# A change to a kernel

A Trainium2 kernel in raw Bass. Each change is traced through the code before it is run; then its result is given, and at the end why.

## The inputs

The reference program's inputs, by name, type and shape:

~~~text
L0_attn_x: float32 [8, 256, 128]
L0_attn_gamma: float32 [1, 1, 128]
L0_attn_beta: float32 [1, 1, 128]
L0_attn_w_qkv: float32 [128, 384]
L0_attn_w_out: float32 [128, 128]
L0_attn_b_out: float32 [128]
L0_ffn_Wr: float32 [8, 128]
L0_ffn_br: float32 [8]
L0_ffn_W1: float32 [8, 512, 128]
L0_ffn_b1: float32 [8, 512]
L0_ffn_W2: float32 [8, 128, 512]
L0_ffn_b2: float32 [8, 128]
L0_ffn_ln_w: float32 [128]
L0_ffn_ln_b: float32 [128]
L0_c: float32 [8, 128]
L0_wmod: float32 [128, 768]
L1_attn_weight_qkv: float32 [128, 384]
L1_attn_out_w: float32 [128, 128]
L1_attn_out_b: float32 [128]
L1_ffn_rW: float32 [128, 8]
L1_ffn_rb: float32 [8]
L1_ffn_W1: float32 [8, 128, 512]
L1_ffn_b1: float32 [8, 512]
L1_ffn_W2: float32 [8, 512, 128]
L1_ffn_b2: float32 [8, 128]
L1_ffn_sW1: float32 [2, 128, 512]
L1_ffn_sb1: float32 [2, 512]
L1_ffn_sW2: float32 [2, 512, 128]
L1_ffn_sb2: float32 [2, 128]
L1_c: float32 [8, 128]
L1_wmod: float32 [128, 768]
~~~

## The kernel

This version passes the check below. Parts that the changes do not touch are left out, as marked.

~~~python
from contextlib import ExitStack
import concourse.bass as bass
from concourse import mybir
F32 = mybir.dt.float32
F16 = mybir.dt.float16
I32 = mybir.dt.int32
U32 = mybir.dt.uint32
ALU = mybir.AluOpType
ACT = mybir.ActivationFunctionType
AX_X = mybir.AxisListType.X
PE = mybir.EngineType.PE
SCALAR = mybir.EngineType.Activation
P = 128
D = 128
B = 8
N = 256
GB = 2
G = B // GB
T = GB * N
TT = T // P
F = 512
FC = F // P
NE = 8
NSH = 2
NW = 2 * NE + NSH
DH = 32
BAND = D // 4
WSCALE = 64.0
LN_EPS, LN_EPS_FFN = 1e-5, 1e-12
HT = 2 * TT
NB = (2 * HT * P + NE * (P - 1)) // P
SLOTS = NB * P
CH = 4
SIZES = (1, 3, 4, 4, 4, 4, 3)
NCH = len(SIZES)
CHUNK = [k for k, n in enumerate(SIZES) for _ in range(n)]
PLACE = [b for n in SIZES for b in range(n)]
STG = 3
GR = 3
LEAD = 4
ROWS0 = ("ca1", "sa", "ga", "gab", "cb1", "sb", "gblw", "gblb")
ROWS1 = ("ga", "gab", "cb1", "sb", "gb")
NR0, NR1 = len(ROWS0), len(ROWS1)
PLAN = (
    (-4, 0, "b2_high, x_stats 0 0, late_rows, x_stats 0 1, x_rstd 0 0, gate_rows, late_sa, x_rstd 0 1, "
            "late_mods, split_hi 0, split_hi 1, split_hi 2, rows_store0, modulate_tok 0 0, modulate_tok 0 1, "
            "h_stats 0 0, h_stats 0 1, h_rstd 0 0, late_ca, h_rstd 0 1, normalise 0 0, normalise 0 1, "
            "turn_hn 0 0, gate_rows1, turned_hn 0 0, turn_hn 0 1, keys 0 0, turned_hn 0 1, values 0 0, "
            "keys 0 1, rows_store1, values 0 1, key_max 0 0, base 0 0, exp_keys 0 0, copy_v 0 0, "
            "turn_keys 0 0, copy_e 0 0, key_sums 0 0, key_max 0 1, context 0 0, base 0 1, exp_keys 0 1, "
            "copy_v 0 1, turn_keys 0 1, copy_e 0 1, key_sums 0 1, mask_context 0 0, context 0 1, split_lo 0, "
            "split_lo 1, next_weights 0, context_out 0 0, mask_context 0 1, next_weights 1, scale_context 0 0, "
            "context_out 0 1, split_lo 2, query_context 0 0, scale_context 0 1, next_weights 2, copy_qctx 0 0, "
            "query_context 0 1, split_hi 3, project 0 0, copy_qctx 0 1, split_lo 3, split_hi 4, project 0 1, "
            "add_att 0 0, next_weights 3, split_lo 4, split_hi 5, add_att 0 1, next_weights 4, x2_stats 0 0, "
            "x2_stats 0 1, x2_rstd 0 0, split_hi 6, split_lo 5, split_hi 7, x2_rstd 0 1, modulate2 0 0, "
# ... lines 57 to 291 left out
def build(nc, dram, out):
    with ExitStack() as ctx:
        def sb(name, shape, dt=F32):
            return ctx.enter_context(nc.sbuf_tensor(name, shape, dt))
        def ps(name):
            return ctx.enter_context(nc.psum_tensor(name, [P, T], F32))
        sems = {}
        def sem(name):
            if name not in sems:
                sems[name] = ctx.enter_context(nc.semaphore(name))
            return sems[name]
# ... lines 303 to 314 left out
        X = sb("X", [P, B * N // P, D])
# ... lines 316 to 334 left out
        iota8 = sb("iota8", [P, NE])
        iotab = sb("iotab", [P, NB])
        iotar = sb("iotar", [P, P])
        spare = sb("spare", [P, NB])
        tokens = sb("tokens", [P, 2, HT])
        ones8 = sb("ones8", [P, NE])
# ... lines 341 to 358 left out
        hrow = sb("hrow", [P, 2, HT, D + 2])
        xrow = sb("xrow", [P, 2 * CH, D + 2])
        xsT = sb("xsT", [P, 2, CH * 2 * P], F16)
        g32 = sb("g32", [P, GR, T])
        ysb = sb("ysb", [P, 2 * CH, D])
        yg = sb("yg", [P, 2, 2, TT, D])
        topf = sb("topf", [P, HT, 2])
        gap = sb("gap", [P, HT])
        th = sb("th", [P, HT])
        wt = sb("wt", [P, 3, CH])
        second = sb("second", [P, 2, NB])
        hot = sb("hot", [P, 2, HT, NE])
        sel = sb("sel", [P, HT, NE], F16)
# ... lines 372 to 380 left out
        block_f = sb("block_f", [P, 2 * HT])
        eidf = sb("eidf", [P, NB])
        eid = sb("eid", [P, 2, NB + 1], I32)
        x_raw = sb("x_raw", [P, NB], U32)
        x_at = sb("x_at", [P, 2, NB], U32)
        y_at = sb("y_at", [P, 2, NB], U32)
        bank = [[ps(f"pA{p}{k}") for k in range(2)] for p in range(2)]
        pH = [ps(f"pH{i}") for i in range(2)]
        pT = ps("pT")
        pY = ps("pY")
        rows_dram = nc.dram_tensor("rows_dram", [B, (NR0 + NR1) * D], F32, kind="Internal").ap()
        xtok = [[nc.dram_tensor(f"xtok{l}{h}", [HT * P, D + 2], F32, kind="Internal").ap() for h in range(2)] for l in range(2)]
        ytok = [[nc.dram_tensor(f"ytok{l}{h}", [1 + 2 * HT * P + SLOTS, D], F32, kind="Internal").ap() for h in range(2)]
# ... lines 394 to 423 left out
        started = flat(bufq[0], 2 * HT * NE, [2 * HT, NE])
        past = flat(bufq[0], 4 * HT * NE, [NB, NE])
        in_col = flat(bufq[0], T, [2 * HT, NB], F16)
        lg = flat(bufq[0], 704, [HT, NE])
        top = flat(bufq[0], 768, [HT, 8])
# ... lines 429 to 432 left out
        hsplit = hs_flat.bitcast(F16).rearrange("p (h t d) -> p h t d", h=2, t=HT)
        xs = xs_flat.bitcast(F16).rearrange("p (c d) -> p c d", c=2 * CH)
        ones16 = ones1[:, 0:1].broadcast_to([P, P])
        pT16 = pT[:, :].bitcast(F16)
# ... lines 437 to 440 left out
        def tiles(g):
            return slice(g * TT, (g + 1) * TT)
        def in_half(g):
            return slice((g % 2) * TT, (g % 2 + 1) * TT)
        def kind(l, name):
            return (ROWS1 if l else ROWS0).index(name)
        def row(l, g, name, t):
            return rows[:, g // 2, (g % 2) * GB + t * GB // TT, kind(l, name), :].unsqueeze(1)
        def rowg(l, g, name):
            r = rows[:, g // 2, (g % 2) * GB:(g % 2 + 1) * GB, kind(l, name), :]
            return r.unsqueeze(2).broadcast_to([P, GB, TT // GB, D])
        def rowb(l, g, name):
            return rows[:, g // 2, (g % 2) * GB:(g % 2 + 1) * GB, kind(l, name), :]
        def by_batch(a):
            return a.rearrange("p (b t) d -> p b t d", b=GB)
        def col(which, g, j):
            return cols[:, which, g * GB + j:g * GB + j + 1]
        def bt(a, j):
            return a[:, j * N:(j + 1) * N]
        def tc(a, t):
            return a[:, t * P:(t + 1) * P]
        def b1(w, c):
            return 4 + w * FC + c
        def nth(l, g):
            return l * G + g + 1
        units = []
        for l in range(2):
            for h in range(2):
                shared = [("shared", g, c) for g in (2 * h, 2 * h + 1) for c in range(NSH * FC)] if l else []
                blocks = [("block", l, h, i) for i in range(NB)]
                if l and h:
                    units += shared[:LEAD]
                    rest = shared[LEAD:]
                    for i in range(NB):
                        units += blocks[i:i + 1] + rest[i * len(rest) // NB:(i + 1) * len(rest) // NB]
                else:
                    units += shared + blocks
        at_unit = {u: n for n, u in enumerate(units)}
        def unit_of(l, h, i):
            return at_unit[("block", l, h, i)]
        first = {(l, h): unit_of(l, h, 0) for l in range(2) for h in range(2)}
        def nth_half(l, h):
            return l * 2 + h + 1
        def chunk_no(l, h, i):
            return (l * 2 + h) * NCH + CHUNK[i]
        def chunk_end(ck):
            lh, k = divmod(ck, NCH)
            return unit_of(lh // 2, lh % 2, sum(SIZES[:k + 1]) - 1)
        def in_chunk(i):
            return SIZES[CHUNK[i]]
        def starts_chunk(i):
            return PLACE[i] == 0
        def ends_chunk(i):
            return PLACE[i] == in_chunk(i) - 1
        def y_done(ck):
            return 16 * sum(SIZES[c % NCH] for c in range(ck % 2, ck + 1, 2))
        def mod_bank(k):
            return (pT, pY)[k]
        def row_bank(b):
            return pH[b // 2 % 2]
        def acc(g):
            return bank[0][g % 2] if g // 2 else pY
        def acc_t(g):
            return bank[1][g % 2] if g // 2 else pT
        def rows_sem(l, g):
            return sem(f"rows_in{l}{g // 2}")
        def whole_program(steps):
            def do(name, *args):
                if name in steps:
                    steps[name](*args)
# ... lines 511 to 513 left out
            def at(u, place):
                for call in plan.get((u, place), ()):
                    do(*call)
            do("setup")
            last = len(units)
            for u in range(min(u for u, _ in plan), max(u for u, _ in plan) + 1):
                if 0 <= u + 2 < last and units[u + 2][0] == "block" and starts_chunk(units[u + 2][3]):
                    do("turn_x", *units[u + 2][1:])
                    do("turned_x", *units[u + 2][1:])
                at(u, 0)
                if 0 <= u < last:
                    do("up_" + units[u][0], u, *units[u][1:])
                    do("gelu_" + units[u][0], u, *units[u][1:])
                at(u, 1)
                if 0 <= u - 2 < last:
                    what = units[u - 2]
                    do("down_" + what[0], u - 2, *what[1:])
                    if what[0] == "block" and ends_chunk(what[3]):
                        do("keep_y", u - 2, *what[1:])
                    elif what[0] == "shared" and what[2] == NSH * FC - 1:
                        do("shared_cols", u - 2, what[1])
                at(u, 2)
                if 0 <= u - 4 < last and units[u - 4][0] == "shared" and units[u - 4][2] == NSH * FC - 1:
                    do("shared_turn", units[u - 4][1])
                    do("shared_add", units[u - 4][1])
                at(u, 3)
            do("finish")
        block = ctx.enter_context(nc.Block())
        @block.sync
        def _(sp):
            def w1_load(n):
                if n >= STG:
                    sp.wait_ge(sem("w1_lo"), n - STG + 1)
                sp.dma_start(stage[:, n % STG, :], dram["w1"][n]).then_inc(sem(f"w1_in{n % STG}"), 16)
            def w2_load(n):
                sp.dma_start(w2[:, n, :], dram["w2"][n]).then_inc(sem(f"w2_in{n // NE}"), 16)
            def rows_load(l, h):
                lo, at, n = (NR0, 0, NR1) if l else (2, 2, NR0 - 2)
                src = rows_dram[h * 2 * GB:(h + 1) * 2 * GB, lo * D:(lo + n) * D].partition_broadcast(P)
                dst = rows[:, h, :, at:at + n, :].rearrange("p b r d -> p b (r d)")
                sp.dma_start(dst, src).then_inc(sem(f"rows_in{l}{h}"), 16)
# ... lines 555 to 575 left out
            def rows_store0():
                sp.wait_ge(sem("rows_made0"), 1)
                sp.dma_start(rows_dram[:, 2 * D:NR0 * D], rowc[:, 2:NR0, :].rearrange("b r d -> b (r d)")
                             ).then_inc(sem("rows_out0"), 16)
                sp.wait_ge(sem("rows_out0"), 16)
                for h in range(2):
                    rows_load(0, h)
            def rows_store1():
                sp.wait_ge(sem("rows_made1"), 1)
                sp.dma_start(rows_dram[:, NR0 * D:(NR0 + NR1) * D],
                             rowc1.rearrange("b r d -> b (r d)")).then_inc(sem("rows_out1"), 16)
            def next_weights(n):
                if n + STG < NW:
                    w1_load(n + STG)
                if n >= NE:
                    w2_load(n)
            def x_rows(l, g):
                h = g // 2
                sp.wait_ge(sem("pw"), nth_half(l, h))
                dst = xtok[l][h].rearrange("(p t) d -> p t d", t=HT)[:, in_half(g), :]
                sp.dma_start(dst, hrow[:, h, in_half(g), :]).then_inc(sem(f"x_rows{l}{h}"), 16)
            def next_rows(h):
                sp.wait_ge(sem("rows_out1"), 16)
                sp.wait_ge(sem("route"), nth_half(0, h))
                rows_load(1, h)
            def y_load(l, g):
                p, h = g % 2, g // 2
                if p == 0:
                    for ck in (chunk_no(l, h, NB - 1) - 1, chunk_no(l, h, NB - 1)):
                        sp.wait_ge(sem(f"y_out{ck % 2}"), y_done(ck))
                if l == 1 and h == 0:
                    sp.wait_ge(sem("x_ffn"), 2 + p + 1)
                elif l == 0 and h:
                    sp.wait_ge(sem("x_ffn"), p + 1)
                elif l and h:
                    sp.wait_ge(sem("x_out"), p + 1)
                for k in range(2):
# ... lines 613 to 615 left out
            def out_store(l, g):
                if l:
                    sp.wait_ge(sem("x_out"), g + 1)
                    sp.dma_start(out[:, tiles(g), :], X[:, tiles(g), :]).then_inc(sem("out_done"), 16)
            def finish():
                sp.wait_ge(sem("out_done"), 16 * G)
            whole_program({"setup": setup, "rows_store0": rows_store0, "rows_store1": rows_store1, "next_weights": next_weights, "x_rows": x_rows, "next_rows": next_rows, "y_load": y_load,
                           "out_store": out_store, "finish": finish})
        @block.tensor
        def _(pe):
            def mm(o, w, x, start=True, stop=True):
                return nc.tensor.matmul(o, w, x, start=start, stop=stop)
            def transposes(o, src, done):
                for t in range(TT):
                    last = nc.tensor.transpose(tc(o, t), src(t), ident[:, :])
                last.then_inc(done, 1)
            def rows_of(h):
                for n in range(2 * GB):
                    b = 2 * GB * h + n
                    last = mm(row_bank(b)[:, b % 2 * 2 * D:(b % 2 + 1) * 2 * D],
                              silu[:, b:b + 1].broadcast_to([P, P]), wmod[0][:, 0:2 * D])
                last.then_inc(sem("sa_ready"), 1)
            def mods(l):
                pe.wait_ge(sem(f"modin_in{l + 1}"), 16)
                for k in range(2):
                    last = mm(mod_bank(k)[0:B, 0:3 * D], silu[:, l * B:(l + 1) * B], wmod[l][:, k * 3 * D:(k + 1) * 3 * D])
                last.then_inc(sem("mod_ready"), 1)
            def setup():
                pe.wait_ge(sem("modin_in0"), 16)
                pe.wait_ge(sem("silu"), 1)
                rows_of(0)
                mods(0)
                pe.wait_ge(sem("consts"), 1)
                pe.wait_ge(sem("att0_in"), 16)
            def late_rows():
                pe.wait_ge(sem("sa_made"), 1)
                pe.wait_ge(sem("ca_made"), 1)
                rows_of(1)
            def late_mods():
                pe.wait_ge(sem("rows_made0"), 1)
                mods(1)
                for n, k in enumerate((0, 1, 5)):
                    last = mm(pY[:, 3 * D + n * B:3 * D + (n + 1) * B], wmod[1][:, k * D:(k + 1) * D], silu[:, B:2 * B])
                last.then_inc(sem("mod_cols"), 1)
            def turn_hn(l, g):
                pe.wait_ge(sem("hn"), nth(l, g))
                transposes(bank[g % 2][0], lambda t: hn[g % 2][:, t, :], sem("hn_turned"))
            def keys(l, g):
                pe.wait_ge(sem("hnT"), nth(l, g))
                mm(bank[g % 2][1][:, :], wk, hnT[g % 2][:, :]).then_inc(sem("k_ready"), 1)
            def values(l, g):
                for t in range(TT):
                    last = mm(tc(bank[g % 2][0], t), tc(hnT[g % 2], t), wv)
                last.then_inc(sem("v_ready"), 1)
            def turn_keys(l, g):
                pe.wait_ge(sem("exp_done"), nth(l, g))
                transposes(bank[g % 2][1], lambda t: tc(eT[g % 2], t), sem("e_turned"))
            def context(l, g):
                p = g % 2
                pe.wait_ge(sem("e_tok"), nth(l, g))
                pe.wait_ge(sem("v_tok"), nth(l, g))
                for b in range(GB):
                    for t in range(TT // GB):
                        n = b * TT // GB + t
                        last = mm(tc(bank[p][0], b), tc(v_tok[p], n), tc(e_tok[p], n), start=(t == 0),
                                  stop=(t == TT // GB - 1))
                last.then_inc(sem("ctx_ready"), 1)
            def context_out(l, g):
                pe.wait_ge(sem("ctxm"), nth(l, g))
                for b in range(GB):
                    last = mm(tc(bank[g % 2][1], b), ctxm[g % 2][:, b, :], wout)
                last.then_inc(sem("ctxw_ready"), 1)
            def query_context(l, g):
                pe.wait_ge(sem("ctxw"), nth(l, g))
                mm(bank[g % 2][0][:, 0:GB * D], wqT, ctxw[g % 2].rearrange("p b d -> p (b d)")).then_inc(sem("qctx_ready"), 1)
# ... lines 691 to 702 left out
            def turn_h(l, g):
                pe.wait_ge(sem("h2_tok"), nth(l, g))
                transposes(bank[g % 2][0], lambda t: hn[g % 2][:, t, :], sem("h_turned"))
            def logits(l, g):
                p = g % 2
                pe.wait_ge(sem("hT"), nth(l, g))
                for t in range(TT):
                    last = mm(bank[p][1][:, t * NE:(t + 1) * NE], tc(hT[p], t), wr[l])
                last.then_inc(sem("logits"), 1)
# ... lines 712 to 724 left out
            def invert(l, h):
                pe.wait_ge(sem("placed"), nth_half(l, h))
                n = 2 * HT
                for kt in range(n):
                    last = mm(bank[1][1][:, 192:192 + NB], in_row[:, kt, :], in_col[:, kt, :], start=(kt == 0), stop=(kt == n - 1))
                last.then_inc(sem("inverted"), 1)
            def bands(n):
# ... lines 732 to 765 left out
            def scores(l, g):
                p = g % 2
                pe.wait_ge(sem("v_tok"), nth(l, g))
                pe.wait_ge(sem("k_done"), g + 1)
                for t in range(TT):
                    b, j = divmod(t, TT // GB)
                    last = mm(bt(bank[p][b], j), tc(qT[p], t), bt(kT[p], b))
                last.then_inc(sem("scores"), 1)
            def turn_prob(l, g):
                p = g % 2
                pe.wait_ge(sem("exp_done"), nth(l, g))
                for b in range(GB):
                    for k in range(2):
                        for j in range(2):
                            last = nc.tensor.transpose(tc(bank[p][b], 2 * k + j), tc(prob[p][:, 2 * b + j, :], k), ident[:, :])
                last.then_inc(sem("prob_turned"), 1)
            def mix(l, g):
                p = g % 2
                pe.wait_ge(sem("probT_s"), g + 1)
                pe.wait_ge(sem("probT_v"), g + 1)
                for b in range(GB):
                    for k in range(2):
                        last = mm(bt(bank[p][0], b), tc(v_tok[p], 2 * b + k), probT[p][:, b, k, :], start=(k == 0), stop=(k == 1))
                last.then_inc(sem("mix_ready"), 1)
            expert = {}
            def load_eid(l, h):
                pe.wait_ge(sem("eid"), l * 2 + h + 1)
                if l == 0 and h == 0:
                    pe.wait_ge(sem("w1_lo"), NE)
                    pe.wait_ge(sem("w2_in0"), 16 * NE)
                    pe.wait_ge(sem("b2_made"), 1)
                    pe.wait_ge(sem("pick_made"), 1)
                expert[(l, h)] = nc.values_load_multi_w_load_instructions(
                    eid[0:1, h, 0:NB], engines=[PE], min_val=0, max_val=NE - 1,
                    skip_runtime_bounds_check_because="the vector engine clamps it to the last expert")[1]
            turned = {"shared": 0, "chunks": 0}
            def turn_x(l, h, i):
                ck = chunk_no(l, h, i)
                pe.wait_ge(sem(f"xs_in{ck % 2}"), y_done(ck))
                if ck:
                    pe.wait_ge(sem("xsT"), ck)
# ... lines 807 to 809 left out
                if turned["shared"]:
                    pe.wait_ge(sem("shared_done"), turned["shared"])
                for b in range(in_chunk(i)):
                    for k in range(2):
                        last = nc.tensor.transpose(tc(pT16, 2 * b + k), tc(xs[:, ck % 2 * CH + b, 0:2 * D], k), ident16[:, :])
                last.then_inc(sem("turned"), 1)
                turned["chunks"] += 1
            def up_block(u, l, h, i):
                ck = chunk_no(l, h, i)
                if starts_chunk(i):
                    pe.wait_ge(sem("xsT"), ck + 1)
                if u >= 2:
                    pe.wait_ge(sem("gelu"), u - 1)
                e = expert[(l, h)][i] + l * NE
                x = xsT[:, ck % 2, PLACE[i] * 2 * P:(PLACE[i] + 1) * 2 * P]
                for c in range(FC):
                    o, w = tc(pH[u % 2], c), slice(c * P, (c + 1) * P)
                    mm(o, w1[:, bass.ds(e, 1), 0, w], tc(x, 0), stop=False)
                    mm(o, w1[:, bass.ds(e, 1), 0, w], tc(x, 1), start=False, stop=False)
                    last = mm(o, w1[:, bass.ds(e, 1), 1, w], tc(x, 0), start=False)
                last.then_inc(sem("up"), 1)
            def down_block(u, l, h, i):
                ck = chunk_no(l, h, i)
                pe.wait_ge(sem("gelu"), u + 1)
                if starts_chunk(i) and ck:
                    pe.wait_ge(sem("y_kept"), ck)
                if i == 0 and l and h == 0:
                    pe.wait_ge(sem("sT"), 2)
                e = expert[(l, h)][i] + l * NE
                o = tc(pY, PLACE[i])
                for c in range(FC):
                    mm(o, tc(g32[:, u % GR, :], c), w2[:, bass.ds(e, 1), c * P:(c + 1) * P], start=(c == 0), stop=False)
                mm(o, pick[:, bass.ds(e, 1), :], b2r[:, :], start=False).then_inc(sem("down"), 1)
            def up_shared(u, g, c8):
                s, c = divmod(c8, FC)
                if g == 0 and c8 == 0:
                    pe.wait_ge(sem("w1_lo"), NW)
                    pe.wait_ge(sem("w2_in1"), 16 * NE)
                    pe.wait_ge(sem("w2_in2"), 16 * NSH)
                if c8 == 0:
                    pe.wait_ge(sem("xT"), g + 1)
                pe.wait_ge(sem("gelu"), u - 1)
                o, w = pH[u % 2][:, :], slice(c * P, (c + 1) * P)
                x = xT[g % 2]
                mm(o, w1[:, 2 * NE + s, 0, w], x[:, 0, :], stop=False)
                mm(o, w1[:, 2 * NE + s, 0, w], x[:, 1, :], start=False, stop=False)
                mm(o, w1[:, 2 * NE + s, 1, w], x[:, 0, :], start=False).then_inc(sem("up"), 1)
            def down_shared(u, g, c8):
                s, c = divmod(c8, FC)
                pe.wait_ge(sem("gelu"), u + 1)
                if c8 == 0 and g == 0:
                    pe.wait_ge(sem("y_kept"), 2 * NCH)
                if c8 == 0 and g == 1:
                    pe.wait_ge(sem("sT"), 1)
                mm(acc(g)[:, :], w2[:, 2 * NE + s, c * P:(c + 1) * P], g32[:, u % GR, :], start=(c8 == 0),
                   stop=(c8 == NSH * FC - 1)).then_inc(sem("down"), 1)
            def shared_turn(g):
                pe.wait_ge(sem("sT"), g + 1)
                if g < 2:
                    pe.wait_ge(sem("xsT"), turned["chunks"])
                    turned["shared"] = g + 1
                else:
                    pe.wait_ge(sem("x_at"), 4)
                transposes(acc_t(g), lambda t: tc(sT[g % 2], t), sem("s_turned"))
            whole_program({
                "setup": setup, "late_rows": late_rows, "late_mods": late_mods, "turn_hn": turn_hn, "keys": keys, "values": values, "turn_keys": turn_keys,
                "context": context, "context_out": context_out, "query_context": query_context, "project": project,
# ... lines 877 to 880 left out
                "up_shared": up_shared, "down_shared": down_shared, "shared_turn": shared_turn})
        @block.scalar
        def _(act):
            S = nc.scalar
            def rows_from(h):
                act.wait_ge(sem("sa_ready"), h + 1)
                src = row_bank(4 * h)[:, :].rearrange("p (b k d) -> p b k d", b=2, k=2)
                S.activation(rows[:, h, 0:2, 1, :], src[:, :, 0, :], ACT.Copy)
                S.activation(rows[:, h, 0:2, 0, :], src[:, :, 1, :], ACT.Copy, bias=1.0).then_inc(sem("sa_made"), 1)
            def setup():
                act.wait_ge(sem("modin_in0"), 16)
                S.activation(sig[:, :], modin[:, 0:2 * B], ACT.Exp, scale=-1.0).then_inc(sem("exp_c"), 1)
                rows_from(0)
            def late_sa():
                rows_from(1)
            def b2_high():
                act.wait_ge(sem("consts"), 1)
                act.wait_ge(sem("b2_in0"), 16)
                S.activation(b2r[0:2 * NE, :], b2t[0:2 * NE, :], ACT.Copy)
                act.wait_ge(sem("b2_in1"), 16)
                S.activation(b2r[BAND:BAND + 2 * NE, :], b2t[BAND:BAND + 2 * NE, :], ACT.Copy).then_inc(sem("b2_hi"), 1)
# ... lines 902 to 922 left out
            def exp_keys(l, g):
                p = g % 2
                act.wait_ge(sem("negmax"), nth(l, g))
                for b in range(GB):
                    last = S.activation(bt(eT[p], b), bt(bank[p][1], b), ACT.Exp, bias=negmax[p][:, b:b + 1],
                                        accum_out=esum[p][:, b:b + 1])
                last.then_inc(sem("exp_done"), 1)
            def copy_v(l, g):
                if l:
                    act.wait_ge(sem("sum_ready2"), g + 1)
                else:
                    act.wait_ge(sem("v_ready"), nth(l, g))
                S.activation(v_tok[g % 2][:, :], bank[g % 2][0][:, :], ACT.Copy).then_inc(sem("v_tok"), 1)
            def copy_e(l, g):
                act.wait_ge(sem("e_turned"), nth(l, g))
                S.activation(e_tok[g % 2], bank[g % 2][1][:, :], ACT.Copy).then_inc(sem("e_tok"), 1)
            def copy_h(l, g):
                p = g % 2
                act.wait_ge(sem("h_turned"), nth(l, g))
                last = S.activation(hT[p], bank[p][0][:, :], ACT.Copy)
                if l:
                    if g >= 2:
                        act.wait_ge(sem("s_turned"), g - 1)
                    last = S.activation(xT[p][:, 0, :], bank[p][0][:, :], ACT.Copy)
                last.then_inc(sem("hT"), 1)
            def route_tanh(l, h):
                act.wait_ge(sem("gap"), nth_half(l, h))
                S.activation(th[:, :], gap[:, :], ACT.Tanh, scale=0.5).then_inc(sem("th"), 1)
            def low_bands(n):
                def step(l, g):
                    p = g % 2
                    act.wait_ge(sem(f"bands_ready{n}"), g + 1)
                    S.activation(low[p][:, 0, :], bank[p][0][:, :], ACT.Copy)
                    S.activation(low[p][:, 1, :], bank[p][1][:, :], ACT.Copy).then_inc(sem(f"low{n}"), 1)
                return step
            def exp_scores(l, g):
                p = g % 2
                act.wait_ge(sem("negmax"), nth(l, g))
                for t in range(TT):
                    b, j = divmod(t, TT // GB)
                    last = S.activation(prob[p][:, t, :], bt(bank[p][b], j), ACT.Exp, bias=negmax[p][:, t:t + 1],
                                        accum_out=esum[p][:, t:t + 1])
                last.then_inc(sem("exp_done"), 1)
            def copy_prob(l, g):
                p = g % 2
                act.wait_ge(sem("prob_turned"), g + 1)
                S.activation(probT[p][:, 0, :, :].rearrange("p k n -> p (k n)"), bank[p][0][:, :], ACT.Copy
                             ).then_inc(sem("probT_s"), 1)
            def copy_mix(l, g):
                act.wait_ge(sem("mix_ready"), g + 1)
                S.activation(yT[g % 2][:, :], bank[g % 2][0][:, :], ACT.Copy).then_inc(sem("yT"), 1)
            expert = {}
            def load_eid_act(l, h):
                act.wait_ge(sem("eid"), l * 2 + h + 1)
                expert[(l, h)] = nc.values_load_multi_w_load_instructions(
                    eid[0:1, h, 0:NB], engines=[SCALAR], min_val=0, max_val=NE - 1,
                    skip_runtime_bounds_check_because="the vector engine clamps it to the last expert")[1]
            def gelu_block(u, l, h, i):
                act.wait_ge(sem("up"), u + 1)
                if u >= GR:
                    act.wait_ge(sem("down"), u - GR + 1)
                e = expert[(l, h)][i]
                for c in range(FC):
                    last = S.activation(tc(g32[:, u % GR, :], c), tc(pH[u % 2], c), ACT.Gelu,
                                        bias=vecs[:, bass.ds(e * FC + b1(l * NE, c), 1)], scale=1.0 / WSCALE)
                last.then_inc(sem("gelu"), 1)
            def gelu_shared(u, g, c8):
                act.wait_ge(sem("up"), u + 1)
                act.wait_ge(sem("down"), u - GR + 1)
                n = b1(2 * NE + c8 // FC, c8 % FC)
                S.activation(g32[:, u % GR, :], pH[u % 2][:, :], ACT.Gelu, bias=vecs[:, n:n + 1],
                             scale=1.0 / WSCALE).then_inc(sem("gelu"), 1)
            def shared_cols(u, g):
                p = g % 2
                act.wait_ge(sem("down"), u + 1)
                for j in range(GB):
                    last = S.activation(bt(sT[p], j), bt(acc(g), j), ACT.Identity, bias=col(3, g, j), scale=col(2, g, j))
                last.then_inc(sem("sT"), 1)
            whole_program({
# ... lines 1002 to 1004 left out
                "load_eid_act": load_eid_act, "gelu_block": gelu_block, "gelu_shared": gelu_shared, "shared_cols": shared_cols})
        @block.vector
        def _(dve):
            V = nc.vector
            chain = [0]
            def link(ins):
                chain[0] += 1
                ins.then_inc(sem("vector_chain"), 1)
                dve.wait_ge(sem("vector_chain"), chain[0])
            def stats(src, p, done):
                for t in range(TT):
                    last = V.bn_stats(st6[p][:, t, :], src(t))
                link(last)
                for t in range(TT):
                    last = V.bn_aggr(mv[p][:, t, :], st6[p][:, t, :])
                last.then_inc(sem(done), 1)
            def rows_from(h):
                dve.wait_ge(sem("sa_ready"), h + 1)
                src = row_bank(4 * h + 2)[:, :].rearrange("p (b k d) -> p b k d", b=2, k=2)
                V.tensor_scalar(rows[:, h, 2:4, 0, :], src[:, :, 1, :], 1.0, None, ALU.add)
                V.tensor_copy(rows[:, h, 2:4, 1, :], src[:, :, 0, :]).then_inc(sem("ca_made"), 1)
            def gates(l):
# ... lines 1027 to 1032 left out
                for n, g in enumerate((modr[:, 2, :], modr[:, 5, :])):
                    V.tensor_scalar(signr[:, 2 * l + n, :], g, 0.0, 2.0, ALU.is_ge, ALU.mult)
                    last = V.tensor_scalar(magr[:, 2 * l + n, :], g, -1.0, None, ALU.mult)
                link(last)
                for n, g in enumerate((modr[:, 2, :], modr[:, 5, :])):
# ... lines 1038 to 1042 left out
                if l == 0:
                    dve.wait_ge(sem("bvec_in"), 16)
                    V.tensor_copy(rowc[:, 2, :], signr[:, 0, :])
                    V.tensor_tensor(rowc[:, 3, :], signr[:, 0, :], bvec[:, 0, :], ALU.mult)
                    V.tensor_scalar(rowc[:, 4, :], modr[:, 4, :], 1.0, None, ALU.add)
                    V.tensor_copy(rowc[:, 5, :], modr[:, 3, :])
                    V.tensor_tensor(rowc[:, 6, :], signr[:, 1, :], bvec[:, 1, :], ALU.mult)
# ... lines 1050 to 1056 left out
            def setup():
                dve.wait_ge(sem("exp_c"), 1)
                link(V.tensor_scalar(sig[:, :], sig[:, :], 1.0, None, ALU.add))
                link(V.reciprocal(sig[:, :], sig[:, :]))
                V.tensor_tensor(silu[:, :], sig[:, :], modin[:, 0:2 * B], ALU.mult).then_inc(sem("silu"), 1)
                rows_from(0)
            def gate_rows():
                gates(0)
                dve.wait_ge(sem("b2_hi"), 1)
                V.tensor_tensor(b2r[BAND:BAND + 2 * NE, :], b2t[BAND:BAND + 2 * NE, :], b2r[BAND:BAND + 2 * NE, :],
                                ALU.subtract).then_inc(sem("b2_made"), 1)
            def late_ca():
                rows_from(1)
            def gate_rows1():
# ... lines 1071 to 1083 left out
                link(V.tensor_scalar(sb2[:, 0:1], sb2[:, 1:2], 1.0 / NSH, None, ALU.mult))
                V.tensor_scalar(cols[:, 3, :], gate, sb2[:, 0:1], None, ALU.mult).then_inc(sem("cols_made"), 1)
            def split_lo(n):
                dve.wait_ge(sem("w1_hi"), n + 1)
                V.scalar_tensor_tensor(out=w1[:, n, 1, :], in0=stage[:, n % STG, :], scalar=WSCALE, in1=w1[:, n, 0, :],
                                       op0=ALU.mult, op1=ALU.subtract).then_inc(sem("w1_lo"), 1)
            def x_stats(l, g):
                if l or g >= 2:
                    dve.wait_ge(sem("logits"), nth(l, g) - 2)
                if l:
                    dve.wait_ge(sem("x_ffn"), g + 1)
                else:
                    dve.wait_ge(sem(f"x_in{g // 2}"), 16)
                stats(lambda t: X[:, g * TT + t, :], g % 2, "x_mv")
# ... lines 1098 to 1108 left out
            def modulate_tok(l, g):
                dve.wait_ge(sem("x_rstd"), nth(l, g))
                dve.wait_ge(sem("sa_made"), g // 2 + 1)
                dve.wait_ge(sem("ca_made"), g // 2 + 1)
                modulate(l, g, h_tok[g % 2], "ca1", "sa", "h_tok")
            def h_stats(l, g):
                dve.wait_ge(sem("h_tok"), nth(l, g))
                stats(lambda t: h_tok[g % 2][:, t, :], g % 2, "h_mv")
# ... lines 1117 to 1126 left out
            def key_max(l, g):
                p = g % 2
                dve.wait_ge(sem("k_ready"), nth(l, g))
                V.tensor_reduce(negmax[p][:, 0:GB], bank[p][1][:, :].rearrange("p (b n) -> p b n", b=GB), AX_X, ALU.max,
                                negate=True).then_inc(sem("negmax"), 1)
            def key_sums(l, g):
                p = g % 2
                dve.wait_ge(sem("exp_done"), nth(l, g))
                link(V.reciprocal(rsum[p][:, 0:GB], esum[p][:, 0:GB]))
                V.tensor_scalar(rsum_s[p][:, 0:GB], rsum[p][:, 0:GB], float(DH) ** -0.5, None,
                                ALU.mult).then_inc(sem("rsum_s"), 1)
            def mask_context(l, g):
                p = g % 2
                dve.wait_ge(sem("ctx_ready"), nth(l, g))
                dve.wait_ge(sem("consts"), 1)
                V.tensor_tensor(ctxm[p], bank[p][0][:, 0:GB * D].rearrange("p (b d) -> p b d", d=D),
                                heads[:, :].unsqueeze(1).broadcast_to([P, GB, D]), ALU.mult).then_inc(sem("ctxm"), 1)
            def scale_context(l, g):
                p = g % 2
                dve.wait_ge(sem("ctxw_ready"), nth(l, g))
                dve.wait_ge(sem("rsum_s"), nth(l, g))
                for b in range(GB):
                    last = V.tensor_scalar(ctxw[p][:, b, :], tc(bank[p][1], b), rsum_s[p][:, b:b + 1], None, ALU.mult)
                last.then_inc(sem("ctxw"), 1)
            def copy_qctx(l, g):
                p = g % 2
                dve.wait_ge(sem("qctx_ready"), nth(l, g))
                V.tensor_tensor(qctx[p], bank[p][0][:, 0:GB * D].rearrange("p (b d) -> p b d", d=D), rowb(l, g, "ga"),
                                ALU.mult).then_inc(sem("qctx"), 1)
# ... lines 1156 to 1179 left out
            def x_gblb(l, g):
                if l == 0:
                    x = by_batch(X[:, tiles(g), :])
                    dve.wait_ge(sem("h2_tok"), nth(l, g))
                    V.tensor_tensor(x, x, rowg(l, g, "gblb"), ALU.add).then_inc(sem("x_gblb"), 1)
            def gate_w(l, g):
                dve.wait_ge(sem("hn_turned"), nth(l, g))
                dve.wait_ge(sem("outw_in"), 16)
                V.tensor_tensor(outwb[g % 2], outwT[:, :].unsqueeze(1).broadcast_to([P, GB, D]), rowb(l, g, "ga"),
                                ALU.mult).then_inc(sem("outwb"), 1)
            def cast_h(l, g):
                dve.wait_ge(sem("hnT"), nth(l, g))
                V.tensor_copy(h16[g % 2], hnT[g % 2][:, :]).then_inc(sem("h16"), 1)
            def copy_q(l, g):
                dve.wait_ge(sem("sum_ready0"), g + 1)
                V.tensor_scalar(qT[g % 2], bank[g % 2][0][:, :], float(D) ** -0.5, None, ALU.mult).then_inc(sem("q_done"), 1)
            def copy_k(l, g):
                dve.wait_ge(sem("sum_ready1"), g + 1)
                V.tensor_copy(kT[g % 2], bank[g % 2][0][:, :]).then_inc(sem("k_done"), 1)
            def score_max(l, g):
                p = g % 2
                dve.wait_ge(sem("scores"), g + 1)
                for b in range(GB):
                    last = V.tensor_reduce(negmax[p][:, 2 * b:2 * b + 2], bank[p][b][:, :].rearrange("p (j n) -> p j n", j=2),
                                           AX_X, ALU.max, negate=True)
                last.then_inc(sem("negmax"), 1)
            def score_sums(l, g):
                dve.wait_ge(sem("exp_done"), nth(l, g))
                V.reciprocal(rsum[g % 2][:, :], esum[g % 2][:, :]).then_inc(sem("rsum"), 1)
            def copy_prob_v(l, g):
                p = g % 2
                dve.wait_ge(sem("prob_turned"), g + 1)
                V.tensor_copy(probT[p][:, 1, :, :].rearrange("p k n -> p (k n)"), bank[p][1][:, :]).then_inc(sem("probT_v"), 1)
            def x2_stats(l, g):
                dve.wait_ge(sem("x_att"), nth(l, g))
                stats(lambda t: X[:, g * TT + t, :], g % 2, "x2_mv")
            def modulate2(l, g):
                p = g % 2
                dve.wait_ge(sem("x2_rstd"), nth(l, g))
                dve.wait_ge(rows_sem(l, g), 16)
                modulate(l, g, hn[p], "cb1", "sb", "h2_tok")
# ... lines 1221 to 1230 left out
            def split_xt(l, g):
                if l:
                    p = g % 2
                    dve.wait_ge(sem("hT"), nth(l, g))
                    V.tensor_tensor(xT[p][:, 1, :], hT[p], xT[p][:, 0, :], ALU.subtract).then_inc(sem("xT"), 1)
# ... lines 1236 to 1257 left out
            def route_weights(l, h):
                dve.wait_ge(sem("th"), nth_half(l, h))
                p0, drop = (hrow[:, h, :, D + k:D + k + 1].rearrange("p t k -> p (t k)") for k in range(2))
                if l:
                    dve.wait_ge(sem(f"x_rows0{h}"), 32)
                else:
                    dve.wait_ge(sem(f"rows_out{h}"), 16)
                V.tensor_scalar(p0, th[:, :], 0.5, 0.5, ALU.mult, ALU.add)
                V.tensor_scalar(drop, th[:, :], -1.0, None, ALU.mult).then_inc(sem("pw"), 1)
            def place(l, h):
                o = bank[1][1]
# ... lines 1269 to 1271 left out
                V.tensor_tensor(ranked[:, :, :].rearrange("p (k t) e -> p k (t e)", k=2), hots,
                                o[:, 64:64 + HT * NE].unsqueeze(1).broadcast_to([P, 2, HT * NE]), ALU.mult)
                link(V.tensor_scalar(nb_raw[:, :], o[:, 128:128 + NE], float(P - 1), None, ALU.add))
                V.tensor_reduce(rank_f[:, :], ranked[:, :, :], AX_X, ALU.add)
                link(V.tensor_scalar(nb[:, :], nb_raw[:, :], 7, None, ALU.arith_shift_right))
                V.tensor_copy(rank_i[:, :], rank_f[:, :])
                link(V.tensor_tensor_scan(out=ends[:, :], data0=ones8[:, :], data1=nb[:, :], initial=0.0,
                                          op0=ALU.mult, op1=ALU.add))
                V.tensor_scalar(in_block[:, :], rank_i[:, :], P - 1, None, ALU.bitwise_and)
                link(V.tensor_scalar(block_i[:, :], rank_i[:, :], 7, None, ALU.arith_shift_right))
                V.tensor_tensor(in_row[:, :, :], iotar[:, :].unsqueeze(1).broadcast_to([P, n, P]),
                                in_block[:, :].unsqueeze(2).broadcast_to([P, n, P]), ALU.is_equal)
                link(V.tensor_tensor(starts[:, :], ends[:, :], nb[:, :], ALU.subtract))
                V.tensor_tensor(past[:, :, :], ends[:, :].unsqueeze(1).broadcast_to([P, NB, NE]),
                                iotab[:, :].unsqueeze(2).broadcast_to([P, NB, NE]), ALU.is_le)
                link(V.tensor_tensor(started[:, :, :].rearrange("p (k t) e -> p k (t e)", k=2).rearrange(
                                         "p k (t e) -> p (k t) e", e=NE),
# ... lines 1289 to 1291 left out
                link(V.tensor_reduce(first_b[:, :], started[:, :, :], AX_X, ALU.add))
                V.tensor_scalar(eid[:, h, 0:NB], eidf[:, :], float(NE - 1), None, ALU.min).then_inc(sem("eid"), 1)
                link(V.tensor_tensor(block_f[:, :], first_b[:, :], block_i[:, :], ALU.add))
                link(V.tensor_tensor(in_col[:, :, :], iotab[:, :].unsqueeze(1).broadcast_to([P, n, NB]),
                                     block_f[:, :].unsqueeze(2).broadcast_to([P, n, NB]), ALU.is_equal))
                V.tensor_tensor(in_col[:, :, :], in_col[:, :, :],
                                tokens[:, :, :].rearrange("p k t -> p (k t)").unsqueeze(2).broadcast_to([P, n, NB]),
                                ALU.mult).then_inc(sem("placed"), 1)
            def indices(l, h):
                o = bank[1][1][:, 192:192 + NB]
                dve.wait_ge(sem("inverted"), nth_half(l, h))
                V.tensor_scalar(x_raw[:, :], o, float(HT * P - 1), None, ALU.add)
                V.tensor_scalar(second[:, h, :], o, float(HT * P), None, ALU.is_gt)
                link(V.scalar_tensor_tensor(out=eidf[:, :], in0=o, scalar=0.0, in1=spare[:, :], op0=ALU.is_equal, op1=ALU.mult))
                V.tensor_tensor(y_at[:, h, :], eidf[:, :], o, ALU.add)
                V.tensor_scalar(x_at[:, h, :], x_raw[:, :], HT * P - 1, None, ALU.bitwise_and).then_inc(sem("x_at"), 1)
            def turned_x(l, h, i):
                ck = chunk_no(l, h, i)
                size = in_chunk(i) * 2 * P
                dve.wait_ge(sem("turned"), ck + 1)
                if ck >= 2:
                    dve.wait_ge(sem("up"), chunk_end(ck - 2) + 1)
                n = in_chunk(i)
                c0 = ck % 2 * CH
                p0, drop = (xrow[:, c0:c0 + n, D + k:D + k + 1].rearrange("p c k -> p (c k)") for k in range(2))
                if ck >= 3:
                    dve.wait_ge(sem("y_kept"), ck - 2)
                w = wt[:, ck % 3, 0:n]
                link(V.tensor_tensor(w, drop, second[:, h, i:i + n], ALU.mult))
                V.tensor_tensor(w, w, p0, ALU.add).then_inc(sem("wt"), 1)
                V.tensor_copy(xsT[:, ck % 2, 0:size], pT16[:, 0:size]).then_inc(sem("xsT"), 1)
            def keep_y(u, l, h, i):
                ck = chunk_no(l, h, i)
                n = in_chunk(i)
                dve.wait_ge(sem("down"), u + 1)
                if ck >= 2:
                    dve.wait_ge(sem(f"y_out{ck % 2}"), y_done(ck - 2))
                dve.wait_ge(sem("wt"), ck + 1)
                for b in range(n):
                    last = V.tensor_scalar(ysb[:, ck % 2 * CH + b, :], tc(pY, b), wt[:, ck % 3, b:b + 1], None, ALU.mult)
                last.then_inc(sem("y_kept"), 1)
            def combine(l, g):
                p, h = g % 2, g // 2
                dve.wait_ge(sem(f"yg_in{p}"), 32 * nth_half(l, h))
                y0, y1 = yg[:, p, 0, :, :], yg[:, p, 1, :, :]
                link(V.tensor_tensor(y0, y0, y1, ALU.add))
                if l == 0:
                    for k in range(2):
                        last = V.tensor_tensor(y0, y0, hsplit[:, h, in_half(g), k * D:(k + 1) * D], ALU.add)
                        if k == 0:
                            link(last)
                else:
                    last = V.tensor_tensor(by_batch(y0), by_batch(y0), rowg(l, g, "gb"), ALU.mult)
                last.then_inc(sem("z"), 1)
            def z_stats(l, g):
                if l == 0:
                    dve.wait_ge(sem("z"), nth(l, g))
                    stats(lambda t: yg[:, g % 2, 0, t, :], g % 2, "z_mv")
# ... lines 1350 to 1367 left out
            def shared_add(g):
                dve.wait_ge(sem("s_turned"), g + 1)
                dve.wait_ge(sem("x2_rstd"), nth(1, g))
                V.tensor_tensor(X[:, tiles(g), :], acc_t(g)[:, :].rearrange("p (t d) -> p t d", d=D), X[:, tiles(g), :],
                                ALU.add).then_inc(sem("shared_done"), 1)
            whole_program({
# ... lines 1374 to 1381 left out
                "add_ffn": add_ffn, "x_gblb": x_gblb, "shared_add": shared_add})
        @block.gpsimd
        def _(pool):
            O = nc.gpsimd
            chain = [0]
            def link(ins):
                chain[0] += 1
                ins.then_inc(sem("pool_chain"), 1)
                pool.wait_ge(sem("pool_chain"), chain[0])
            def rstd_of(name, which=0):
                def step(l, g):
                    if name != "z" or l == 0:
                        p = g % 2
                        pool.wait_ge(sem(name + "_mv"), nth(l, g))
                        link(O.tensor_tensor(veps[p][:, :], mv[p][:, :, 1], eps[:, which, :], ALU.add))
                        O.tensor_tensor(rstd[p][:, :], veps[p][:, :], neghalf[:, :], ALU.pow).then_inc(sem(name + "_rstd"), 1)
                return step
            def setup():
# ... lines 1400 to 1413 left out
                O.tensor_copy(ident16[:, :], ident[:, :]).then_inc(sem("consts"), 1)
                pool.wait_ge(sem("consts"), 1)
                O.tensor_tensor(pick[:, :, :], ident[:, 0:2 * NE].unsqueeze(2).broadcast_to([P, 2 * NE, P]),
                                ident[:, BAND:BAND + 2 * NE].unsqueeze(2).broadcast_to([P, 2 * NE, P]), ALU.add
                                ).then_inc(sem("pick_made"), 1)
                O.iota(iota8[:, :], [[1, NE]], base=0, channel_multiplier=0, allow_small_or_imprecise_dtypes=True)
                O.iota(iotab[:, :], [[1, NB]], base=0, channel_multiplier=0, allow_small_or_imprecise_dtypes=True)
                O.iota(iotar[:, :], [[1, P]], base=0, channel_multiplier=0, allow_small_or_imprecise_dtypes=True)
                O.iota(spare[:, :], [[P, NB]], base=1 + 2 * HT * P, channel_multiplier=1, allow_small_or_imprecise_dtypes=True)
                O.iota(tokens[:, :, :], [[HT * P, 2], [1, HT]], base=1, channel_multiplier=HT, allow_small_or_imprecise_dtypes=True)
                link(O.memset(ones1[:, :], 1.0))
                O.affine_select(out=below[:, :], in_=ones16, compare_op=ALU.is_gt, fill=0.0, base=0,
                                pattern=[[1, P]], channel_multiplier=-1).then_inc(sem("route_consts"), 1)
            def gather(l, h, i):
                ck = chunk_no(l, h, i)
                if i == 0:
                    pool.wait_ge(sem("x_at"), nth_half(l, h))
                    pool.wait_ge(sem(f"x_rows{l}{h}"), 32)
                if starts_chunk(i) and ck >= 2:
                    pool.wait_ge(sem("xsT"), ck - 1)
                O.indirect_dma_start(out=xrow[:, ck % 2 * CH + PLACE[i], :], out_offset=None, in_=xtok[l][h],
                                     in_offset=bass.IndirectOffsetOnAxis(ap=x_at[:, h, i:i + 1], axis=0)
                                     ).then_inc(sem(f"xs_in{ck % 2}"), 16)
            def scatter(l, h, i):
                ck = chunk_no(l, h, i)
                if starts_chunk(i):
                    pool.wait_ge(sem("y_kept"), ck + 1)
                O.indirect_dma_start(out=ytok[l][h], out_offset=bass.IndirectOffsetOnAxis(ap=y_at[:, h, i:i + 1], axis=0),
                                     in_=ysb[:, ck % 2 * CH + PLACE[i], :], in_offset=None
                                     ).then_inc(sem(f"y_out{ck % 2}"), 16)
            whole_program({
                "setup": setup, "x_rstd": rstd_of("x"), "h_rstd": rstd_of("h"),
                "x2_rstd": rstd_of("x2"), "z_rstd": rstd_of("z", 1), "gather": gather, "scatter": scatter})
INPUTS = ("modin", "x", "bvec", "br", "vecs", "att0", "att1", "b2", "w1", "w2")
def kernel(**inputs):
    import numpy as np
    import concourse.bacc as bacc
    from concourse.bass_utils import run_bass_kernel_spmd
    v = {k: np.asarray(a) for k, a in inputs.items()}
    l0 = {k[3:]: a for k, a in v.items() if k.startswith("L0_")}
    l1 = {k[3:]: a for k, a in v.items() if k.startswith("L1_")}
    def by_chunk(b):
        return b.reshape(-1, FC, P).transpose(2, 0, 1).reshape(P, -1)
    def down(w):
        return w.reshape(-1, FC, P, D).transpose(0, 2, 1, 3).reshape(-1, P, F)
# ... lines 1459 to 1475 left out
    dram = {n: nc.dram_tensor(f"in_{n}", arrays[f"in_{n}"].shape, F32, kind="ExternalInput").ap() for n in INPUTS}
    out = nc.dram_tensor("out", (P, B * N // P, D), F32, kind="ExternalOutput").ap()
# ... lines 1478 to 1481 left out
~~~

## The check

Each version is built for the chip and then run in the instruction-level simulator with its race detector on. The run must end, and the outputs must be finite and agree with the reference within bounds. A version can fail by a data race, a semaphore race, a deadlock, NaN or inf, wrong values, a read of memory that it has not written, or a refusal by the build. The simulator fills memory that was never written with NaN and refuses most reads of bytes that still belong to an earlier tile. The race detector takes semaphore waits and drains, with what follows from them, as order. Queue order serves between TensorE's matmuls and transposes, except in the row-tile case below; on another engine it does not order a compute instruction's write after an earlier compute instruction's read, whatever the distance. It also counts as data races, when nothing orders them, two engines on one PSUM bank and 32-partition quadrant, reads included; two matmuls from different row tiles of one tiling mode into one bank and quadrant; and two Pool instructions in which different Q7 cores both read or both write the same 16 partitions, the cores being counted from each operand's start partition. A wait on an engine's compute instruction covers its earlier compute instructions. Most reads of SBUF or PSUM bytes last written under another tensor's name are refused, padding included.

## Change 1, to the kernel above

~~~diff
--- before.py
+++ after.py
@@ -492,6 +492,15 @@
             return PLACE[i] == 0
         def ends_chunk(i):
             return PLACE[i] == in_chunk(i) - 1
+        def block_no(l, h, i):
+            return (l * 2 + h) * NB + i
+        def blocks_to(ck):
+            return ck // NCH * NB + sum(SIZES[:ck % NCH])
+        def slot_kept(l, h, i):
+            n = block_no(l, h, i) - 1
+            while n >= 0 and PLACE[n % NB] != PLACE[i]:
+                n -= 1
+            return n + 1
         def y_done(ck):
             return 16 * sum(SIZES[c % NCH] for c in range(ck % 2, ck + 1, 2))
         def mod_bank(k):
@@ -528,7 +537,7 @@
                 if 0 <= u - 2 < last:
                     what = units[u - 2]
                     do("down_" + what[0], u - 2, *what[1:])
-                    if what[0] == "block" and ends_chunk(what[3]):
+                    if what[0] == "block":
                         do("keep_y", u - 2, *what[1:])
                     elif what[0] == "shared" and what[2] == NSH * FC - 1:
                         do("shared_cols", u - 2, what[1])
@@ -831,8 +840,8 @@
             def down_block(u, l, h, i):
                 ck = chunk_no(l, h, i)
                 pe.wait_ge(sem("gelu"), u + 1)
-                if starts_chunk(i) and ck:
-                    pe.wait_ge(sem("y_kept"), ck)
+                if slot_kept(l, h, i):
+                    pe.wait_ge(sem("y_kept"), slot_kept(l, h, i))
                 if i == 0 and l and h == 0:
                     pe.wait_ge(sem("sT"), 2)
                 e = expert[(l, h)][i] + l * NE
@@ -858,7 +867,7 @@
                 s, c = divmod(c8, FC)
                 pe.wait_ge(sem("gelu"), u + 1)
                 if c8 == 0 and g == 0:
-                    pe.wait_ge(sem("y_kept"), 2 * NCH)
+                    pe.wait_ge(sem("y_kept"), 2 * NB)
                 if c8 == 0 and g == 1:
                     pe.wait_ge(sem("sT"), 1)
                 mm(acc(g)[:, :], w2[:, 2 * NE + s, c * P:(c + 1) * P], g32[:, u % GR, :], start=(c8 == 0),
@@ -1315,21 +1324,21 @@
                 c0 = ck % 2 * CH
                 p0, drop = (xrow[:, c0:c0 + n, D + k:D + k + 1].rearrange("p c k -> p (c k)") for k in range(2))
                 if ck >= 3:
-                    dve.wait_ge(sem("y_kept"), ck - 2)
+                    dve.wait_ge(sem("y_kept"), blocks_to(ck - 2))
                 w = wt[:, ck % 3, 0:n]
                 link(V.tensor_tensor(w, drop, second[:, h, i:i + n], ALU.mult))
                 V.tensor_tensor(w, w, p0, ALU.add).then_inc(sem("wt"), 1)
                 V.tensor_copy(xsT[:, ck % 2, 0:size], pT16[:, 0:size]).then_inc(sem("xsT"), 1)
             def keep_y(u, l, h, i):
                 ck = chunk_no(l, h, i)
-                n = in_chunk(i)
+                b = PLACE[i]
                 dve.wait_ge(sem("down"), u + 1)
-                if ck >= 2:
-                    dve.wait_ge(sem(f"y_out{ck % 2}"), y_done(ck - 2))
-                dve.wait_ge(sem("wt"), ck + 1)
-                for b in range(n):
-                    last = V.tensor_scalar(ysb[:, ck % 2 * CH + b, :], tc(pY, b), wt[:, ck % 3, b:b + 1], None, ALU.mult)
-                last.then_inc(sem("y_kept"), 1)
+                if starts_chunk(i):
+                    if ck >= 2:
+                        dve.wait_ge(sem(f"y_out{ck % 2}"), y_done(ck - 2))
+                    dve.wait_ge(sem("wt"), ck + 1)
+                V.tensor_scalar(ysb[:, ck % 2 * CH + b, :], tc(pY, b), wt[:, ck % 3, b:b + 1], None, ALU.mult
+                                ).then_inc(sem("y_kept"), 1)
             def combine(l, g):
                 p, h = g % 2, g // 2
                 dve.wait_ge(sem(f"yg_in{p}"), 32 * nth_half(l, h))
@@ -1436,8 +1445,7 @@
                                      ).then_inc(sem(f"xs_in{ck % 2}"), 16)
             def scatter(l, h, i):
                 ck = chunk_no(l, h, i)
-                if starts_chunk(i):
-                    pool.wait_ge(sem("y_kept"), ck + 1)
+                pool.wait_ge(sem("y_kept"), block_no(l, h, i) + 1)
                 O.indirect_dma_start(out=ytok[l][h], out_offset=bass.IndirectOffsetOnAxis(ap=y_at[:, h, i:i + 1], axis=0),
                                      in_=ysb[:, ck % 2 * CH + PLACE[i], :], in_offset=None
                                      ).then_inc(sem(f"y_out{ck % 2}"), 16)
~~~

### Trace

1. The diff, hunk by hunk.
 - Helpers: `block_no`, `blocks_to` and `slot_kept` are pure Python counts over `NB`, `SIZES` and `PLACE`.
 - `whole_program`: `keep_y` is called for every block unit, not only at a chunk end. This affects every engine that has a `keep_y` step, which in the printed code is the vector engine.
 - `down_block` (TensorE, writes `pY`): the wait on `y_kept` at chunk start becomes a wait for the last block with the same `PLACE`.
 - `down_shared`: the `y_kept` target goes from `2 * NCH` to `2 * NB`.
 - `turned_x`: the `y_kept` target goes from `ck - 2` to `blocks_to(ck - 2)`. It guards `wt`.
 - `keep_y`: one `tensor_scalar` per block reads `tc(pY, b)` and writes one `ysb` slot, with one increment each. The waits on `y_out` and `wt` are made only at chunk start.
 - `scatter`: it waits for `block_no + 1` on each block.

2. Constants. T = 2·256 = 512, TT = 4, HT = 8. NB = (2·8·128 + 8·127) // 128 = 3064 // 128 = 23, and `SIZES` sums to 23. `PLACE` = 0 | 0,1,2 | 0,1,2,3 | 0,1,2,3 | and so on, ending 0,1,2. `y_kept` now rises by 1 per block, to 92 in total, in block order on the vector engine.

3. Do the helper counts match? `blocks_to(1)` = 1, `blocks_to(2)` = 4, `blocks_to(7)` = 23, `blocks_to(8)` = 24. For `down_shared`, the two halves of layer 0 are 46 blocks = `2 * NB`; formerly 14 chunks = `2 * NCH`. These are the same point in the stream, so the target is right.

4. Can `turned_x` wait for itself? The vector stream reaches it two units before the chunk's first block.
 - ck = 3 starts at block 8 and is turned at u = 6. It needs `blocks_to(1)` = 1, and block 0 is kept at u = 2.
 - ck = 8 starts at unit 24 and is turned at u = 22. It needs `blocks_to(6)` = 20, and block 19 is kept at u = 21.
 - ck = 9 starts at unit 27 and is turned at u = 25. It needs 23, and block 22 is kept at u = 24.
 Each target lies earlier in the vector stream. `wt[:, ck % 3]` was last read by the blocks of chunk ck-3, all of which are counted. No deadlock arises here.

5. Is `ysb` still safe? The slot is `ck % 2 * CH + PLACE`. The first block of a chunk waits `y_out{ck % 2} >= y_done(ck - 2)`, which is the full total for all scatters of that parity so far. Later blocks of the chunk follow that wait in the vector stream, and scatters of chunk ck need their own `y_kept`, so no increment of chunk ck can stand in for a missing one. At ck = 2, `y_done(0)` = 16, from one scatter. `scatter` of block n waits n + 1, the increment attached to the write of its own slot. The order holds.

6. Now `down_block`. `slot_kept` by hand:
 - block 0: n = -1, returns 0, no wait;
 - block 1 (place 0): n = 0 has place 0, returns 1;
 - block 2 (place 1): n = 1 and n = 0 both have place 0, returns 0, no wait;
 - block 3 (place 2): returns 0, no wait;
 - block 4 (place 0): n = 3, 2, then 1, returns 2;
 - block 5 (place 1): returns 3;
 - block 8 (place 0): returns 5;
 - block 9 (place 1): returns 6, while block 8 is kept only at count 9.
 Same columns are therefore protected: block 4 overwrites place 0 only after block 1 has been kept.

7. Are different columns of `pY` a separate resource? `ps` allocates `[P, T]` F32, so a row is 512·4 = 2048 bytes, exactly one PSUM bank. All four places of `tc(pY, b)` lie in that bank and on all 128 partitions. The Trainium skill, on the PSUM buffer, states that two engines on one bank and quadrant at once collide even at disjoint columns, and that guarding must be by bank and quadrant, not by address. The question becomes whether the read of place b is ordered against the matmuls into place b+1.

8. Trace blocks 1 and 2 (layer 0, half 0, units 1 and 2).
 - TensorE at u = 3: `up_block` 3, then `down_block` 1, whose last matmul makes `down` 2.
 - Vector at u = 3: `dve.wait_ge(sem("down"), 2)`, then `V.tensor_scalar(ysb[...], tc(pY, 0), ...)`, incrementing `y_kept` to 2.
 - TensorE at u = 4: `up_block` 4 starts chunk 2 and waits `xsT >= 3` and `gelu >= 3`. `xsT` 3 comes from `turned_x` of chunk 2, in the vector stream at u = 2, before `keep_y` of block 1. It does not cover that read.
 - TensorE then runs `down_block` 2: `pe.wait_ge(sem("gelu"), 3)`, no `y_kept` wait, and matmuls into `tc(pY, 1)`.

9. Could `gelu` 3 carry the order? `gelu_block` for unit 2 waits `up >= 3`, and `down` only from u >= 3. `up_block` 2 waits `gelu >= 1`, and its chunk wait was met earlier. None of these depends on `keep_y` of block 1. The vector read at u = 3 and the TensorE write at u = 4 both become possible after `down` 2, with no edge between them.

10. Could unseen plan steps close it? Some calls placed by `at(u, ...)` are left out, as are lines 807 to 809 of `turn_x`, and they could order a particular pair. Take the middle of a chunk: blocks 8 to 11 in chunk 3. `down_block` 9 waits 6 and `down_block` 10 waits 7, while the reads of 8 and 9 yield 9 and 10. `turn_x` for chunk 4 comes at u = 10, before `down_block` 8. The next one, for chunk 5, comes at u = 14. At u = 11 and 12 the printed up/down steps contain no wait on a vector result later than those reads. The pattern recurs over the halves, so one sporadic plan wait cannot close it generally.

11. What closed it formerly? The old `keep_y` ran after the chunk's last `down`, and the next chunk's first matmul waited `y_kept >= ck`. Writers and readers of the bank alternated. That alternation is removed at every mid-chunk block.

12. Does `start=(c == 0)` destroy an unread place? It clears bits over the bank, not data, and each place's group is complete before the next starts. The values in place b survive, so this adds no separate wrong-value fault apart from the collision.

13. Operand legality: `tc(pY, b)` and `wt[:, ck % 3, b:b + 1]` keep the old shapes, with one PSUM input and an F32 output. Nothing here gives the build a reason to refuse.

14. Weighing. Counts, `ysb`, `wt` and the scatters close, and no cycle appears. The remaining fault is the vector read of `pY` place b beside TensorE matmuls into place b+1 of the same bank and quadrants, already met at blocks 1 and 2. The forecast is a data race by PSUM bank conflict.

Verdict before the run: it fails with a data race (chance of passing: 3 in 100).

### Result

The version failed with a data race.

~~~text
PsumBankConflict: PSUM bank conflict (core 0): PE WRITE(pY) and the earlier DVE READ(pY) both use PSUM bank 7, partitions 0-31, and nothing orders them: the earlier instruction is DVE instruction #312 and engine PE is only synchronized with DVE instructions through #311.
Prior Instruction I-14599 : DVE TensorScalarPtr wait:S[down]>=3 out=[dt.float32@ysb_set+640:[[1024, 128], [1, 128]]] in=[dt.float32@pY_set+128:[[512, 128], [1, 128]], dt.float32@wt_set+5:[[12, 128], [1, 1]]] op0=AluOpType.mult reverse0=False op1=AluOpType.bypass reverse1=False apply_transpose=False is_tensor_scalar_addr=False is_scalar_tensor_tensor=False is_tensor_tensor_scan=False negate_second_output=False  update:S[y_kept]++1
Current Instruction I-941 :  PE Matmult out=[dt.float32@pY_set+256:[[512, 128], [1, 128]]] in=[dt.float32@w2_set:R[PE_tmp_939][[9216, 128], [1, 128]], dt.float32@g32_set:[[1536, 128], [1, 128]]] start_tensor_calc=True stop_tensor_calc=False tile_size=(128, 128) tile_position=(0, 0) 
~~~

## Trying a fix

Steps 7 to 11 found this fault. DVE #312 waits `down` >= 3, so it reads block 2 at `pY_set+128`; PE writes block 3 at `pY_set+256`, bank 7, covered only through #311. `slot_kept` guards columns; a repair must make `down_block` await every earlier read.

~~~diff
--- before.py
+++ after.py
@@ -497,9 +497,4 @@
         def blocks_to(ck):
             return ck // NCH * NB + sum(SIZES[:ck % NCH])
-        def slot_kept(l, h, i):
-            n = block_no(l, h, i) - 1
-            while n >= 0 and PLACE[n % NB] != PLACE[i]:
-                n -= 1
-            return n + 1
         def y_done(ck):
             return 16 * sum(SIZES[c % NCH] for c in range(ck % 2, ck + 1, 2))
@@ -841,6 +836,6 @@
                 ck = chunk_no(l, h, i)
                 pe.wait_ge(sem("gelu"), u + 1)
-                if slot_kept(l, h, i):
-                    pe.wait_ge(sem("y_kept"), slot_kept(l, h, i))
+                if block_no(l, h, i):
+                    pe.wait_ge(sem("y_kept"), block_no(l, h, i))
                 if i == 0 and l and h == 0:
                     pe.wait_ge(sem("sT"), 2)
~~~

`block_no` equals the number of earlier blocks, so each block's first matmul follows every earlier `pY` read, while `keep_y` and `scatter` stay per block. The awaited `keep_y` precedes `down_block` in `whole_program`, so the new wait closes no cycle by itself. The remaining risk is the earlier `y_out` wait at chunk start: left-out plan lines place the scatters, and one placed too late would deadlock. A pass is likely. Chance of passing: 87 in 100.

The patched version passed the check.

The run confirms the wait by block number, the per-block `keep_y` and `scatter`, and the forecast's `y_out` risk, named from left-out plan lines, did not come true; no chip run was made. The patch cures the fault and gives up the overlap of one place's read with the next place's matmuls. `y_kept` is raised only by `keep_y`; the shared reads of `pY` are ordered through `sT`.

## Why change 1 failed

The deciding rule is the check's, and the Trainium skill's page on PSUM gives it too: two engines on one bank and quadrant at once collide even at disjoint columns. Before the change, a chunk's reads all followed its last `down`, and the next chunk's first matmul waited `y_kept >= ck`. That page reports error 1004 and mostly wrong data for colliding reads, so a run on a chip can go wrong whenever the two accesses overlap in time.

The trace in hindsight. The forecast was right. Steps 6 and 7 decided it: waits by place, one bank for all places. Step 14's "already met at blocks 1 and 2" does not match the message, which names the read of block 2 and the write of block 3. PE is synchronized through #311, so block 1's read, earlier than #312, was covered by the time of block 3's matmul. Whether it was covered before block 2's matmul is not shown; an unprinted plan step likely ordered that pair, so the "no edge between them" of step 9 rested on left-out lines. Step 10 rightly admitted such steps. The recounted waits 2, 3, 5 and 6 in step 6 hold. The patched version keeps the change's `ysb`, `wt` and scatter waits and passed, which supports the closures in steps 4 and 5.

To carry over. When a PSUM evacuation is split from once per group to once per column slice, check that each later matmul into any slice of that bank and quadrant is ordered after the previous slice's read, not only after the last read of its own columns.
